# Finer start-up: first adjacency unit and first x batch loaded, transposed and masked in halves, with a new row layout for batch 0

A Trainium2 kernel in raw Bass, reviewed for correctness before it was run.

## The reference

~~~python
import numpy as np
import jax
import jax.numpy as jnp
def _softmax(x, axis=-1):
    return jax.nn.softmax(x, axis=axis)
def _gelu(x):
    return jax.nn.gelu(x, approximate=True)
def _silu(x):
    return jax.nn.silu(x)
def _sigmoid(x):
    return jax.nn.sigmoid(x)
def _layernorm(x, axis=-1, eps=1e-05):
    m = jnp.mean(x, axis=axis, keepdims=True)
    v = jnp.var(x, axis=axis, keepdims=True)
    return (x - m) / jnp.sqrt(v + eps)
def _scatter_add(tgt, idx, src, axis=0):
    return tgt.at[idx].add(src)
def _segment_sum(src, seg, n):
    return jax.ops.segment_sum(src, seg, n)
kernel_name = 'mk_adj_resnorm_d1_adj_r2_bf5a75'
def setup_inputs(seed: int=0):
    np.random.seed(seed)
    _w = jnp.asarray
    def _rec_inputs():
        import jax
        import jax.numpy as jnp
        _gk = jax.random.key(seed)
        x = -0.0002928 + 1 * jax.random.normal(jax.random.fold_in(_gk, 1), (8, 1024, 128), jnp.float32)
        _a = jax.random.bernoulli(jax.random.fold_in(_gk, 2), 0.0078125, (8, 1024, 1024))
        _a = jnp.logical_or(_a, jnp.swapaxes(_a, -1, -2))
        _a = jnp.logical_or(_a, jnp.eye(1024, dtype=bool))
        adj = _a.astype(jnp.int32)
        return (x, adj)
    x, adj = _rec_inputs()
    def _L0_gnn_setup():
        import jax, jax.numpy as jnp
        import numpy as np
        B, N, D_IN, D_OUT, R = (8, 1024, 128, 128, 4)
        key = jax.random.key(seed)
        k1, k2, k3, k4 = jax.random.split(key, 4)
        x = jax.random.normal(k1, (B, N, D_IN), dtype=jnp.float32)
        adj = jnp.zeros((1,), dtype=jnp.float32)
        relation = jax.random.randint(k2, (B, N, N), 0, R + 1, dtype=jnp.int32)
        weight = jax.random.normal(k3, (R, D_IN, D_OUT), dtype=jnp.float32) * 0.05
        bias = jax.random.normal(k4, (D_OUT,), dtype=jnp.float32) * 0.05
        return {'x': x, 'adj': adj, 'relation': relation, 'weight': weight, 'bias': bias}
    _L0_gnn_all = _L0_gnn_setup()
    _L0_gnn_in = {k: v for k, v in _L0_gnn_all.items() if k in ('adj', 'weight', 'bias')}
    del _L0_gnn_all
    return {'x': x, 'adj': adj, 'L0_gnn_adj': _L0_gnn_in['adj'], 'L0_gnn_weight': _L0_gnn_in['weight'], 'L0_gnn_bias': _L0_gnn_in['bias']}
def reference(x, adj, L0_gnn_adj, L0_gnn_weight, L0_gnn_bias):
    import jax
    import jax.numpy as jnp
    def _L0_gnn_ref(x, adj, relation, weight, bias):
        import jax, jax.numpy as jnp
        import numpy as np
        B, N, D_IN, D_OUT, R = (8, 1024, 128, 128, 4)
        rel_ids = jnp.arange(1, weight.shape[0] + 1, dtype=relation.dtype)
        masks = (relation[None] == rel_ids[:, None, None, None]).astype(x.dtype)
        h = jnp.einsum('rbnm,bmd->rbnd', masks, x)
        y = jnp.einsum('rbnd,rdo->bno', h, weight)
        return y + bias
    x = _layernorm(x + _L0_gnn_ref(x, L0_gnn_adj, adj, L0_gnn_weight, L0_gnn_bias), axis=-1)
    return x
_drawn_inputs = setup_inputs
def setup_inputs(seed=0):
    import zlib
    import numpy as np
    out = dict(_drawn_inputs(seed))
    spreads = {}
    factors = {'L0_gnn_bias': 2.706}
    for name, (base, spread) in spreads.items():
        noise = np.random.default_rng([zlib.crc32(name.encode()), seed]).standard_normal(out[name].shape)
        drawn = base * np.exp(spread * noise) if base else spread * noise
        out[name] = jnp.asarray(drawn.astype(out[name].dtype))
    for name, factor in factors.items():
        out[name] = (out[name] * factor).astype(out[name].dtype)
    return out
~~~

## The kernel before

This version passed the check below.

~~~python
from contextlib import ExitStack
import concourse.bass as bass
from concourse import mybir
P = 128
FP32 = mybir.dt.float32
BF16 = mybir.dt.bfloat16
FP16 = mybir.dt.float16
INT32 = mybir.dt.int32
UINT16 = mybir.dt.uint16
ALU = mybir.AluOpType
ACT = mybir.ActivationFunctionType
AX = mybir.AxisListType
EPS = 1e-5
LEAST = 2.0 ** -3
MOST = 2.0 ** 15
class Group:
    def __init__(self, b, first, count, index, place):
        self.b, self.first, self.count, self.index, self.place = b, first, count, index, place
        self.bank = index % 2
        self.units = range(first, first + count)
        self.us = slice(first, first + count)
        self.cols = slice(first * P, (first + count) * P)
class Rows:
    def __init__(self, b, first, count, index):
        self.b, self.first, self.count, self.index = b, first, count, index
        self.units = range(first, first + count)
        self.us = slice(first, first + count)
def adj_resnorm_kernel(nc, x, adj, weight, bias, out):
    B, N, D = x.shape
    R = weight.shape[0]
    J = N // P
    EARLY = 2
    HALF = J // 2
    PAIRS = J // 2
    GU = 4
    T_BANKS = 4
    ADJ_SLOTS = 3
    assert J == 8 and R > 1 and B >= 4 and D == P
    def step(b):
        return J if b < EARLY else 2
    def rows_of(tensor, b, first, count):
        S = step(b)
        view = tensor[b].rearrange("(k p s) d -> p k s d", p=P, s=S)
        k, s = divmod(first, S)
        if count >= S:
            return view[:, k:k + count // S, :, :]
        return view[:, k, s:s + count, :]
    def units_of(tile, b, first, count):
        part = tile[:, first:first + count, :]
        return part.rearrange("p (k s) d -> p k s d", s=step(b)) if count >= step(b) else part
    def split(b):
        if b == 0:
            return [(0, 1), (1, 1), (2, 2), (4, 2), (6, 2)]
        if b == 1:
            return [(0, 2), (2, 2), (4, 2), (6, 2)]
        return [(0, 4), (4, 2), (6, 1), (7, 1)] if b == B - 1 else [(0, 4), (4, 4)]
    groups = []
    for b in range(B):
        for place, (first, count) in enumerate(split(b)):
            groups.append(Group(b, first, count, len(groups), place))
    sets = [Rows(b, 0, J, b) for b in range(B - 1)] + [Rows(B - 1, 0, 4, B - 1), Rows(B - 1, 4, 4, B)]
    LAST = len(groups) - 4
    def last_group_of(b):
        return max(g.index for g in groups if g.b == b)
    def group_of(b, u):
        return [g.index for g in groups if g.b == b and u in g.units][0]
    def ends_batch(g):
        return g.index == last_group_of(g.b)
    def coming_after(g):
        return range(GU, J) if g.index == LAST else groups[g.index + 1].units
    def unit_no(b, u):
        return J * b + u
    def pair_no(b, k):
        return PAIRS * b + k
    def alone(b, u):
        return b == 0 or (b == 1 and u < 2)
    def loads_of(b, k):
        return 16 * len([c for c in range(b % ADJ_SLOTS, b + 1, ADJ_SLOTS) if not alone(c, 2 * k)])
    def pairs_checked_by(g):
        first = [1, 2, 2, 3, 4, 5, 6, 7, 8, 11, 13]
        if g.index < len(first):
            return first[g.index]
        return min(PAIRS * (g.b + 1) + (2 if ends_batch(g) else 0), PAIRS * B)
    ctx = ExitStack()
    with ctx:
        def sb(name, shape, dt):
            return ctx.enter_context(nc.sbuf_tensor(name, shape, dt))
        def pb(name, shape, dt):
            return ctx.enter_context(nc.psum_tensor(name, shape, dt))
        def sem(name):
            return ctx.enter_context(nc.semaphore(name))
        ident = sb("ident", [P, P], BF16)
        ones = sb("ones", [P, 1], FP32)
        row_of_ones = sb("row_of_ones", [1, P], FP32)
        bias_row = sb("bias_row", [1, D], FP32)
        minus = sb("minus", [P, 1], FP32)
        eps = sb("eps", [P, 1], FP32)
        bias_sb = sb("bias_sb", [P, D], FP32)
        w_sb = sb("w_sb", [P, R, D], FP32)
        adj_sb = sb("adj_sb", [P, ADJ_SLOTS, J, N], INT32)
        junk = sb("junk", [P, 2, 2, N], BF16)
        mask_t = sb("mask_t", [P, 2, J, N], BF16)
        x_sb = sb("x_sb", [P, B, J, D], FP32)
        x_hi = sb("x_hi", [P, 2, J, D], FP16)
        x_lo = sb("x_lo", [P, 2, J, D], FP16)
        row_max = sb("row_max", [P, B, J], FP32)
        h_all = sb("h_all", [P, R, GU * P], FP32)
        rows = x_sb
        stats = sb("stats", [P, J, 6], FP32)
        moments = sb("moments", [P, B, J, 2], FP32)
        std = sb("std", [P, J], FP32)
        first_guess = sb("first_guess", [P, J], FP32)
        once, twice = (sb(name, [P, J], FP32) for name in ("once", "twice"))
        sixteenth, product, better, minus_mean = (sb(name, [P, J], FP32) for name in
                                                  ("sixteenth", "product", "better", "minus_mean"))
        rstd = sb("rstd", [P, B, J], FP32)
        shift = sb("shift", [P, B, J], FP32)
        squares = sb("squares", [P, B * PAIRS], FP32)
        odd = sb("odd", [P, 3], FP32)
        high = sb("high", [P, 1], FP32)
        worst = sb("worst", [P, 1], FP32)
        found = sb("found", [P, 1], FP32)
        again = sb("again", [1, 1], INT32)
        ids_t = [pb(f"ids_t{n}", [P, J, P], BF16) for n in range(T_BANKS)]
        h_ps = [pb(f"h_ps{n}", [P, GU * P], FP32) for n in range(2)]
        y_ps = pb("y_ps", [P, GU, D], FP32)
        small = pb("small", [P, 4, J], FP32)
        guess, square, whole, inverse = (small[:, n, :] for n in range(4))
        mean, variance = moments[:, :, :, 0], moments[:, :, :, 1]
        def y_of(g):
            if g.index <= LAST:
                return y_ps
            return ids_t[g.index - LAST][:, :, :].bitcast(FP32).rearrange("p j q -> p (j q)").rearrange("p (n d) -> p n d", d=D)
        s_w = sem("weights_loaded")
        s_bias = sem("bias_loaded")
        s_spread = sem("bias_spread")
        s_biased = sem("bias_ready")
        s_unit = [[sem(f"unit_loaded{b}{u}") if alone(b, u) else None for u in range(J)] for b in range(EARLY)]
        s_x = [sem(f"x_loaded{b}") for b in range(B)]
        s_adj = [[sem(f"adj_loaded{slot}{k}") for k in range(PAIRS)] for slot in range(ADJ_SLOTS)]
        s_out = sem("rows_stored")
        s_last = sem("last_rows_stored")
        s_zero = sem("ident_zeroed")
        s_ident = sem("ident_ready")
        s_const = sem("constants_ready")
        s_still = sem("zeros_ready")
        s_tr = sem("units_transposed")
        s_mask = sem("units_masked")
        s_check = sem("pairs_checked")
        s_hi0, s_lo0 = sem("half_of_first_hi_ready"), sem("half_of_first_lo_ready")
        s_hi = sem("hi_ready")
        s_lo = sem("lo_ready")
        s_rm = sem("row_maxima_ready")
        s_xb = sem("xb_ready")
        s_prod = sem("groups_multiplied")
        s_h = sem("h_copied")
        s_y = sem("groups_projected")
        s_sum = sem("groups_summed")
        s_var = sem("variances_ready")
        s_std = sem("std_ready")
        s_guess = sem("guess_ready")
        s_rstd = sem("rstd_ready")
        s_rstd_last = sem("last_rstd_ready")
        s_norm = sem("rows_normalised")
        s_aside = sem("last_rows_normalised_by_act")
        s_done = sem("last_rows_normalised_by_dve")
        s_found = sem("found_ready")
        s_count = sem("count_ready")
        s_again = sem("again_ready")
        s_entered = sem("second_pass_entered")
        g_w = sem("g_weights_loaded")
        g_x = sem("g_x_loaded")
        g_adj = [sem(f"g_adj_loaded{n}") for n in range(PAIRS)]
        g_out, g_batch = sem("g_rows_stored"), sem("g_batches_stored")
        g_hi, g_rest, g_mid, g_lo, g_xb = (sem(f"g_{n}_ready") for n in ("hi", "rest", "mid", "lo", "xb"))
        g_cast, g_tr, g_mask = sem("g_units_cast"), sem("g_units_transposed"), sem("g_units_masked")
        g_prod, g_h, g_y = sem("g_products_done"), sem("g_h_copied"), sem("g_projected")
        g_sum, g_stats, g_var = sem("g_summed"), sem("g_stats"), sem("g_var")
        g_std, g_norm = sem("g_std"), sem("g_normalised")
        g_root = [sem(f"g_root{n}") for n in range(4)]
        NG = 2
        ids = adj_sb[:, 1, 0:4, :].bitcast(BF16).rearrange("p a (c j q) -> p (a c) j q", j=J, q=P)
        xb = adj_sb[:, 2, 0:2, :].bitcast(FP32).rearrange("p t (j d) -> p t j d", d=D)
        parts = [x_hi[:, 0].bitcast(BF16), x_hi[:, 1].bitcast(BF16), x_lo[:, 0].bitcast(BF16)]
        rest = xb[:, 1]
        masks = mask_t[:, 0]
        S = J
        x_v, adj_v, out_v = (t.rearrange("b (p s) d -> b p s d", s=S) for t in (x, adj, out))
        def halves(t, n):
            return t[..., n * GU * P:(n + 1) * GU * P]
        def wait_for_stores(engine):
            engine.wait_ge(s_out, 16 * (B - 1))
            engine.wait_ge(s_last, 16 * len(sets[B - 1:]))
        def wait_for_rstd(engine, r):
            engine.wait_ge(s_rstd_last if r.index == B else s_rstd, 1 if r.index == B else r.index + 1)
        def second_pass(engine, program):
            engine.wait_ge(s_again, 1)
            with engine.If(engine.value_load(again[0:1, 0:1], min_val=0, max_val=P) > 0):
                engine.drain()
                wait_for_stores(engine)
                engine.sem_inc(s_entered, 1)
                engine.wait_ge(s_entered, 5)
                program(engine)
        def second_sp(sp):
            sp.dma_start(w_sb[:, 1:R, :], weight[1:R].rearrange("r d o -> d r o")).then_inc(g_w, 16)
            with sp.Fori(0, B) as b:
                sp.dma_start(x_sb[:, 0], x_v[b]).then_inc(g_x, 16)
                for k in range(PAIRS):
                    sp.dma_start(adj_sb[:, 0, 2 * k:2 * k + 2, :], adj_v[b, :, 2 * k:2 * k + 2, :]).then_inc(g_adj[k], 16)
                for g in range(NG):
                    sp.wait_ge(g_norm, NG * b + g + 1)
                    sp.dma_start(out_v[b, :, g * GU:(g + 1) * GU, :], rows[:, 1, g * GU:(g + 1) * GU, :]).then_inc(g_out, 16)
                sp.wait_ge(g_out, 16 * NG * (b + 1))
                sp.sem_inc(g_batch, 1)
        def second_pool(pool):
            with pool.Fori(0, B) as b:
                pool.wait_ge(g_x, 16 * (b + 1))
                nc.gpsimd.tensor_tensor(xb[:, 0], x_sb[:, 0],
                                        bias_sb[:, :].unsqueeze(1).to_broadcast([P, J, D]),
                                        ALU.add).then_inc(g_xb, 1)
        def second_act(act):
            with act.Fori(0, B) as b:
                for u in range(J):
                    act.wait_ge(g_adj[u // 2], 16 * (b + 1))
                    nc.scalar.activation(ids[:, u].rearrange("p (k s) q -> p k s q", s=S),
                                         adj_sb[:, 0, u, :].rearrange("p (k q s) -> p k s q", q=P, s=S),
                                         ACT.Relu).then_inc(g_cast, 1)
                act.wait_ge(g_x, 16 * (b + 1))
                nc.scalar.activation(parts[0], x_sb[:, 0], ACT.Copy).then_inc(g_hi, 1)
                for g in range(NG):
                    for r in range(R):
                        done = R * (NG * b + g) + r
                        act.wait_ge(g_prod, done + 1)
                        nc.scalar.activation(h_all[:, r, :], h_ps[r % 2][:, :], ACT.Copy).then_inc(g_h, 1)
                    act.wait_ge(g_var, NG * b + g + 1)
                    us = slice(g * GU, (g + 1) * GU)
                    nc.scalar.activation(std[:, us], variance[:, 0, us], ACT.Sqrt, scale=0.25,
                                         bias=eps[:, 0:1]).then_inc(g_std, 1)
        def second_pe(pe):
            pe.wait_ge(g_w, 16)
            with pe.Fori(0, B) as b:
                for g in range(NG):
                    for n in range(GU):
                        pe.wait_ge(g_cast, J * b + GU * g + n + 1)
                        if g:
                            pe.wait_ge(g_mask, R * GU * (NG * b + g))
                        for j in range(J):
                            last = nc.tensor.transpose(ids_t[n][:, j, :], ids[:, g * GU + n, j, :], ident[:, :])
                        last.then_inc(g_tr, 1)
                    pe.wait_ge(g_hi, b + 1)
                    pe.wait_ge(g_lo, b + 1)
                    for r in range(R):
                        done = R * (NG * b + g) + r
                        pe.wait_ge(g_mask, GU * (done + 1))
                        if r >= 2:
                            pe.wait_ge(g_h, done - 1)
                        for j in range(J):
                            for n, part in enumerate(parts):
                                last = nc.tensor.matmul(
                                    h_ps[r % 2][:, :], part[:, j, :], halves(masks[:, j, :], r % 2),
                                    start=(j == 0 and n == 0), stop=(j == J - 1 and n == len(parts) - 1))
                        last.then_inc(g_prod, 1)
                    pe.wait_ge(g_h, R * (NG * b + g + 1))
                    for n in range(GU):
                        for r in range(R):
                            last = nc.tensor.matmul(y_ps[:, n, :], h_all[:, r, n * P:(n + 1) * P],
                                                    w_sb[:, r, :], start=(r == 0), stop=(r == R - 1))
                    last.then_inc(g_y, 1)
        def second_dve(dve):
            with dve.Fori(0, B) as b:
                dve.wait_ge(g_hi, b + 1)
                nc.vector.tensor_tensor(rest, x_sb[:, 0], parts[0], ALU.subtract).then_inc(g_rest, 1)
                dve.wait_ge(g_rest, b + 1)
                nc.vector.tensor_copy(parts[1], rest).then_inc(g_mid, 1)
                dve.wait_ge(g_mid, b + 1)
                nc.vector.tensor_tensor(parts[2], rest, parts[1], ALU.subtract).then_inc(g_lo, 1)
                for g in range(NG):
                    us = slice(g * GU, (g + 1) * GU)
                    for r in range(R):
                        if r >= 2:
                            dve.wait_ge(g_prod, R * (NG * b + g) + r - 1)
                        for n in range(GU):
                            dve.wait_ge(g_tr, J * b + GU * g + n + 1)
                            at = (r % 2 * GU + n) * P
                            nc.vector.tensor_scalar(masks[:, :, at:at + P], ids_t[n][:, :, :], float(r + 1),
                                                    None, ALU.is_equal).then_inc(g_mask, 1)
                    dve.wait_ge(g_xb, b + 1)
                    dve.wait_ge(g_y, NG * b + g + 1)
                    nc.vector.tensor_tensor(rows[:, 1, us, :], y_ps[:, :, :], xb[:, 0, us, :], ALU.add).then_inc(g_sum, 1)
                    dve.wait_ge(g_sum, NG * b + g + 1)
                    for u in range(g * GU, (g + 1) * GU):
                        last = nc.vector.bn_stats(stats[:, u, :], rows[:, 1, u, :])
                    last.then_inc(g_stats, 1)
                    dve.wait_ge(g_stats, NG * b + g + 1)
                    nc.vector.memset(square[:, us], 0.0)
                    for u in range(g * GU, (g + 1) * GU):
                        last = nc.vector.bn_aggr(moments[:, 0, u, :], stats[:, u, :])
                    last.then_inc(g_var, 1)
                    dve.wait_ge(g_std, NG * b + g + 1)
                    nc.vector.reciprocal(guess[:, us], std[:, us]).then_inc(g_root[0], 1)
                    dve.wait_ge(g_root[0], NG * b + g + 1)
                    nc.vector.scalar_tensor_tensor(out=square[:, us], in0=variance[:, 0, us], scalar=EPS,
                                                   in1=guess[:, us], op0=ALU.add, op1=ALU.mult).then_inc(g_root[1], 1)
                    dve.wait_ge(g_root[1], NG * b + g + 1)
                    nc.vector.scalar_tensor_tensor(out=whole[:, us], in0=square[:, us], scalar=0.25,
                                                   in1=std[:, us], op0=ALU.mult, op1=ALU.add).then_inc(g_root[2], 1)
                    dve.wait_ge(g_root[2], NG * b + g + 1)
                    nc.vector.reciprocal(rstd[:, 0, us], whole[:, us]).then_inc(g_root[3], 1)
                    dve.wait_ge(g_root[3], NG * b + g + 1)
                    for u in range(g * GU, (g + 1) * GU):
                        last = nc.vector.tensor_scalar(rows[:, 1, u, :], rows[:, 1, u, :], mean[:, 0, u:u + 1],
                                                       rstd[:, 0, u:u + 1], ALU.subtract, ALU.mult)
                    last.then_inc(g_norm, 1)
        block = ctx.enter_context(nc.Block(no_gpsimd_drain=True))
        @block.sync
        def _(sp):
            def load_x(b):
                sp.dma_start(units_of(x_sb[:, b], b, 0, J), rows_of(x, b, 0, J)).then_inc(s_x[b], 16)
            def load_unit(b, u):
                sp.dma_start(adj_sb[:, b, u:u + 1, :], rows_of(adj, b, u, 1)).then_inc(s_unit[b][u], 16)
            def load_adj(b, k):
                slot = b % ADJ_SLOTS
                if b >= ADJ_SLOTS:
                    sp.wait_ge(s_tr, unit_no(b - ADJ_SLOTS, 2 * k + 1) + 1)
                    sp.wait_ge(s_check, pair_no(b - ADJ_SLOTS, k) + 1)
                sp.dma_start(units_of(adj_sb[:, slot], b, 2 * k, 2), rows_of(adj, b, 2 * k, 2)).then_inc(s_adj[slot][k], 16)
            def store(r, signal):
                sp.dma_start(rows_of(out, r.b, r.first, r.count),
                             units_of(rows[:, r.b], r.b, r.first, r.count)).then_inc(signal, 16)
            load_unit(0, 0)
            load_unit(0, 1)
            sp.dma_start(w_sb[:, 0, :], weight[0]).then_inc(s_w, 16)
            for u in range(2, J):
                load_unit(0, u)
            load_unit(1, 0)
            load_x(1)
            load_unit(1, 1)
            for k in range(1, PAIRS):
                load_adj(1, k)
            load_x(2)
            for b in range(EARLY, B):
                for k in range(PAIRS):
                    load_adj(b, k)
                if b + 1 < B:
                    load_x(b + 1)
            for r in sets:
                sp.wait_ge(s_norm, r.index + 1)
                if r.index >= B - 2:
                    sp.wait_ge(s_aside, r.index - (B - 3))
                if r.index == B:
                    sp.wait_ge(s_done, 1)
                store(r, s_last if r.index > B - 2 else s_out)
            second_pass(sp, second_sp)
            wait_for_stores(sp)
        @block.gpsimd
        def _(pool):
            nc.gpsimd.memset(ident[:, :], 0.0).then_inc(s_zero, 1)
            pool.wait_ge(s_zero, 1)
            nc.gpsimd.affine_select(out=ident[:, :], in_=ident[:, :], compare_op=ALU.not_equal, fill=1.0,
                                    base=0, pattern=[[-1, P]], channel_multiplier=1).then_inc(s_ident, 1)
            def split_lo(b):
                pool.wait_ge(s_hi, b + 1)
                if b >= 2:
                    pool.wait_ge(s_prod, last_group_of(b - 2) + 1)
                nc.gpsimd.tensor_tensor(x_lo[:, b % 2], x_sb[:, b], x_hi[:, b % 2],
                                        ALU.subtract).then_inc(s_lo, 1)
            def add_bias(b):
                pool.wait_ge(s_lo, b + 1)
                nc.gpsimd.tensor_tensor(x_sb[:, b], x_sb[:, b],
                                        bias_sb[:, :].unsqueeze(1).to_broadcast([P, J, D]),
                                        ALU.add).then_inc(s_xb, 1)
            s_six, s_gg, s_vgg, s_better, s_root = (sem(n) for n in ("sixteenth_ready", "first_product", "second_product",
                                                                     "factor_ready", "pool_root_ready"))
            def roots(r):
                slot = r.b
                pool.wait_ge(s_var, r.index + 1)
                nc.gpsimd.tensor_scalar(sixteenth[:, r.us], variance[:, slot, r.us], EPS, -1.0 / 16.0,
                                        ALU.add, ALU.mult)
                nc.gpsimd.tensor_scalar(minus_mean[:, r.us], mean[:, slot, r.us], -1.0, None, ALU.mult).then_inc(s_six, 1)
                pool.wait_ge(s_six, r.index + 1)
                pool.wait_ge(s_guess, r.index + 1)
                nc.gpsimd.tensor_tensor(product[:, r.us], sixteenth[:, r.us], first_guess[:, r.us],
                                        ALU.mult).then_inc(s_gg, 1)
                pool.wait_ge(s_gg, r.index + 1)
                nc.gpsimd.tensor_tensor(better[:, r.us], product[:, r.us], first_guess[:, r.us],
                                        ALU.mult).then_inc(s_vgg, 1)
                pool.wait_ge(s_vgg, r.index + 1)
                nc.gpsimd.tensor_scalar(product[:, r.us], better[:, r.us], 0.75, None, ALU.add).then_inc(s_better, 1)
                pool.wait_ge(s_better, r.index + 1)
                nc.gpsimd.tensor_tensor(rstd[:, slot, r.us], product[:, r.us], first_guess[:, r.us],
                                        ALU.mult).then_inc(s_root, 1)
                pool.wait_ge(s_root, r.index + 1)
                nc.gpsimd.tensor_tensor(shift[:, slot, r.us], minus_mean[:, r.us], rstd[:, slot, r.us],
                                        ALU.mult).then_inc(s_rstd, 1)
            def normalise(r, units):
                wait_for_rstd(pool, r)
                slot = r.b
                for u in units:
                    last = nc.gpsimd.tensor_scalar(rows[:, slot, u, :], rows[:, slot, u, :], rstd[:, slot, u:u + 1],
                                                   shift[:, slot, u:u + 1], ALU.mult, ALU.add)
                last.then_inc(s_norm, 1)
            pool.wait_ge(s_biased, 1)
            add_bias(0)
            for b in range(B - 1):
                split_lo(b + 1)
                if b >= 1:
                    roots(sets[b - 1])
                    normalise(sets[b - 1], sets[b - 1].units)
                add_bias(b + 1)
            full, ra, rb = sets[B - 2:]
            roots(full)
            normalise(full, full.units[:4])
            roots(ra)
            normalise(ra, ra.units[:2])
            normalise(rb, rb.units[:1])
            second_pass(pool, second_pool)
        @block.scalar
        def _(act):
            def check(b, k):
                slot = b % ADJ_SLOTS
                at = pair_no(b, k)
                if alone(b, 2 * k):
                    act.wait_ge(s_unit[b][2 * k], 16)
                    act.wait_ge(s_unit[b][2 * k + 1], 16)
                else:
                    act.wait_ge(s_adj[slot][k], loads_of(b, k))
                if at >= 2:
                    act.wait_ge(s_check, at - 1)
                nc.scalar.activation(junk[:, at % 2], adj_sb[:, slot, 2 * k:2 * k + 2, :], ACT.Square,
                                     scale=2.0, bias=minus[:, 0:1],
                                     accum_out=squares[:, at:at + 1]).then_inc(s_check, 1)
            def split_hi(b, js, signal):
                act.wait_ge(s_x[b], 16)
                if b >= 2:
                    act.wait_ge(s_prod, last_group_of(b - 2) + 1)
                    act.wait_ge(s_rm, b - 1)
                nc.scalar.activation(x_hi[:, b % 2, js], x_sb[:, b, js], ACT.Copy).then_inc(signal, 1)
            def copy_h(g):
                act.wait_ge(s_prod, g.index + 1)
                nc.scalar.activation(h_all[:, g.bank, 0:g.count * P], h_ps[g.bank][:, 0:g.count * P], ACT.Copy).then_inc(s_h, 1)
            def root(r):
                act.wait_ge(s_var, r.index + 1)
                nc.scalar.activation(std[:, r.us], variance[:, r.b, r.us], ACT.Sqrt, scale=0.25,
                                     bias=eps[:, 0:1]).then_inc(s_std, 1)
            def normalise(r, units):
                wait_for_rstd(act, r)
                for u in units:
                    last = nc.scalar.activation(rows[:, r.b, u, :], rows[:, r.b, u, :], ACT.Identity,
                                                bias=shift[:, r.b, u:u + 1], scale=rstd[:, r.b, u:u + 1])
                return last
            act.dma_start(units_of(x_sb[:, 0], 0, 0, J), rows_of(x, 0, 0, J)).then_inc(s_x[0], 16)
            act.dma_start(bias_row[:, :], bias.rearrange("(a d) -> a d", a=1)).then_inc(s_bias, 16)
            act.preload_act_table(ACT.Sqrt)
            split_hi(0, slice(0, HALF), s_hi0)
            split_hi(0, slice(HALF, J), s_hi)
            act.wait_ge(s_spread, 1)
            nc.scalar.activation(bias_sb[:, :], y_ps[:, 0, :], ACT.Copy).then_inc(s_biased, 1)
            act.wait_ge(s_const, 1)
            check(0, 0)
            for g in groups[1:LAST]:
                b = g.b
                copy_h(groups[g.index - 1])
                if ends_batch(g):
                    split_hi(b + 1, slice(0, J), s_hi)
                todo = range(pairs_checked_by(groups[g.index - 1]), pairs_checked_by(g))
                for n, at in enumerate(todo):
                    check(at // PAIRS, at % PAIRS)
                    q = groups[g.index - 2] if g.index >= 2 else None
                    if n == 0 and q and ends_batch(q):
                        root(sets[q.b])
            a, c, e, d = groups[LAST:]
            copy_h(groups[LAST - 1])
            for at in range(pairs_checked_by(groups[LAST - 1]), pairs_checked_by(a)):
                check(a.b, at % PAIRS)
            copy_h(a)
            full, ra, rb = sets[B - 2:]
            root(full)
            copy_h(c)
            normalise(full, full.units[4:5])
            copy_h(e)
            root(ra)
            normalise(full, full.units[5:7])
            copy_h(d)
            normalise(full, full.units[7:]).then_inc(s_aside, 1)
            root(rb)
            normalise(ra, ra.units[2:]).then_inc(s_aside, 1)
            normalise(rb, rb.units[1:2]).then_inc(s_aside, 1)
            second_pass(act, second_act)
        @block.tensor
        def _(pe):
            def transpose_unit(b, u):
                slot = b % ADJ_SLOTS
                if alone(b, u):
                    pe.wait_ge(s_unit[b][u], 16)
                elif u % 2 == 0:
                    pe.wait_ge(s_adj[slot][u // 2], loads_of(b, u // 2))
                bank = ids_t[u % T_BANKS]
                if unit_no(b, u) >= T_BANKS:
                    pe.wait_ge(s_mask, unit_no(b, u) - T_BANKS + 1)
                words = adj_sb[:, slot, u, :].bitcast(BF16).rearrange("p (k q s t) -> p k s t q", q=P, s=step(b), t=2)
                for j in range(J):
                    last = nc.tensor.transpose(bank[:, j, :], words[:, j // step(b), j % step(b), 0, :], ident[:, :])
                last.then_inc(s_tr, 1)
            def products(g, n, of):
                todo = [(j, part) for part in (x_hi, x_lo) for j in range(J)]
                lo, hi = len(todo) * n // of, len(todo) * (n + 1) // of
                if n == 0:
                    pe.wait_ge(s_mask, unit_no(g.b, g.units[-1]) + 1)
                    if g.index:
                        pe.wait_ge(s_hi, g.b + 1)
                    if g.index >= 2:
                        pe.wait_ge(s_h, g.index - 1)
                if lo <= J < hi and g.index:
                    pe.wait_ge(s_lo, g.b + 1)
                for j, part in todo[lo:hi]:
                    if g.index == 0 and j % HALF == 0:
                        pe.wait_ge(((s_hi0, s_hi) if part is x_hi else (s_lo0, s_lo))[j // HALF], 1)
                    last = nc.tensor.matmul(h_ps[g.bank][:, 0:g.count * P], part[:, g.b % 2, j, :],
                                            mask_t[:, g.b % 2, j, g.cols], start=(j == 0 and part is x_hi),
                                            stop=(j == J - 1 and part is x_lo))
                if hi == len(todo):
                    last.then_inc(s_prod, 1)
            def project(g):
                pe.wait_ge(s_h, g.index + 1)
                if g.index == 0:
                    pe.wait_ge(s_w, 16)
                    pe.wait_ge(s_biased, 1)
                elif g.index <= LAST:
                    pe.wait_ge(s_sum, g.index)
                for n in range(g.count):
                    last = nc.tensor.matmul(y_of(g)[:, n, :], h_all[:, g.bank, n * P:(n + 1) * P], w_sb[:, 0, :],
                                            start=True, stop=True)
                last.then_inc(s_y, 1)
            def idle_turns(n):
                for _ in range(n):
                    nc.tensor.matmul(h_ps[1][:, :], mask_t[:, 1, 0, 0:P], mask_t[:, 1, 0, 0:GU * P], start=True, stop=True)
            pe.wait_ge(s_still, 1)
            idle_turns(9)
            pe.wait_ge(s_ident, 1)
            transpose_unit(0, 0)
            pe.wait_ge(s_const, 1)
            pe.wait_ge(s_bias, 16)
            nc.tensor.matmul(y_ps[:, 0, :], row_of_ones[:, :], bias_row[:, :], start=True, stop=True).then_inc(s_spread, 1)
            idle_turns(2)
            g = groups[0]
            products(g, 0, 2)
            transpose_unit(0, 1)
            products(g, 1, 2)
            g = groups[1]
            products(g, 0, 2)
            transpose_unit(0, 2)
            project(groups[0])
            products(g, 1, 2)
            transpose_unit(0, 3)
            for g in groups[2:LAST + 1]:
                coming = coming_after(g)
                for n, u in enumerate(coming):
                    transpose_unit(groups[g.index + 1].b, u)
                    if n == (len(coming) - 1 if g.index < LAST else 1):
                        project(groups[g.index - 1])
                    products(g, n, len(coming))
            a, c, e, d = groups[LAST:]
            products(c, 0, 2)
            project(a)
            products(c, 1, 2)
            products(e, 0, 1)
            project(c)
            products(d, 0, 1)
            project(e)
            pe.wait_ge(s_found, 1)
            nc.tensor.matmul(ids_t[0][0:1, 0, 0:2].bitcast(FP32), found[:, :], ones[:, :],
                             start=True, stop=True).then_inc(s_count, 1)
            project(d)
            second_pass(pe, second_pe)
        @block.vector
        def _(dve):
            s_odd, s_high = (sem(n) for n in ("odd_ready", "high_ready"))
            s_st = sem("stats_ready")
            s_worst = sem("worst_ready")
            s_n = [sem(f"root{n}") for n in range(4)]
            def row_maxima(b):
                dve.wait_ge(s_hi, b + 1)
                nc.vector.tensor_reduce(row_max[:, b, :], x_hi[:, b % 2], AX.X, ALU.max,
                                        apply_absolute_value=True).then_inc(s_rm, 1)
            def mask_unit(b, u):
                dve.wait_ge(s_tr, unit_no(b, u) + 1)
                if b >= 2:
                    dve.wait_ge(s_prod, group_of(b - 2, u) + 1)
                nc.vector.tensor_scalar(mask_t[:, b % 2, :, u * P:(u + 1) * P], ids_t[u % T_BANKS][:, :, :].bitcast(UINT16),
                                        1.0, None, ALU.mult).then_inc(s_mask, 1)
            def sum_rows(g):
                dve.wait_ge(s_y, g.index + 1)
                dve.wait_ge(s_xb, g.b + 1)
                nc.vector.tensor_tensor(rows[:, g.b, g.us, :], y_of(g)[:, 0:g.count, :],
                                        x_sb[:, g.b, g.us, :], ALU.add).then_inc(s_sum, 1)
            def statistics(g):
                dve.wait_ge(s_sum, g.index + 1)
                for u in g.units:
                    last = nc.vector.bn_stats(stats[:, u, :], rows[:, g.b, u, :])
                last.then_inc(s_st, 1)
            def combine(r, g, units):
                dve.wait_ge(s_st, g.index + 1)
                for u in units:
                    last = nc.vector.bn_aggr(moments[:, r.b, u, :], stats[:, u, :])
                if units[-1] == r.units[-1]:
                    last.then_inc(s_var, 1)
            def offer_guess(r):
                dve.wait_ge(s_std, r.index + 1)
                if r.index:
                    dve.wait_ge(s_rstd, r.index)
                nc.vector.reciprocal(first_guess[:, r.us], std[:, r.us]).then_inc(s_guess, 1)
            def invert(r):
                dve.wait_ge(s_std, r.index + 1)
                nc.vector.reciprocal(guess[:, r.us], std[:, r.us]).then_inc(s_n[0], 1)
            def times_guess(r):
                dve.wait_ge(s_n[0], 1)
                nc.vector.scalar_tensor_tensor(out=once[:, r.us], in0=variance[:, r.b, r.us], scalar=EPS,
                                               in1=guess[:, r.us], op0=ALU.add, op1=ALU.mult).then_inc(s_n[1], 1)
            def times_guess_again(r):
                dve.wait_ge(s_n[1], 1)
                nc.vector.scalar_tensor_tensor(out=twice[:, r.us], in0=once[:, r.us], scalar=-1.0 / 16.0,
                                               in1=guess[:, r.us], op0=ALU.mult, op1=ALU.mult).then_inc(s_n[2], 1)
            def better_guess(r):
                dve.wait_ge(s_n[2], 1)
                nc.vector.scalar_tensor_tensor(out=rstd[:, r.b, r.us], in0=twice[:, r.us], scalar=0.75,
                                               in1=guess[:, r.us], op0=ALU.add, op1=ALU.mult).then_inc(s_n[3], 1)
            def shift_rows(r):
                dve.wait_ge(s_n[3], 1)
                nc.vector.scalar_tensor_tensor(out=shift[:, r.b, r.us], in0=mean[:, r.b, r.us], scalar=-1.0,
                                               in1=rstd[:, r.b, r.us], op0=ALU.mult, op1=ALU.mult).then_inc(s_rstd_last, 1)
            def normalise(r, units):
                wait_for_rstd(dve, r)
                slot = r.b
                for u in units:
                    last = nc.vector.tensor_scalar(rows[:, slot, u, :], rows[:, slot, u, :], mean[:, slot, u:u + 1],
                                                   rstd[:, slot, u:u + 1], ALU.subtract, ALU.mult)
                last.then_inc(s_done, 1)
            def split_lo(b, js, hi, lo):
                dve.wait_ge(hi, 1)
                nc.vector.tensor_tensor(x_lo[:, b % 2, js], x_sb[:, b, js], x_hi[:, b % 2, js],
                                        ALU.subtract).then_inc(lo, 1)
            def find_far():
                dve.wait_ge(s_rm, B)
                nc.vector.tensor_reduce(odd[:, 0:1], row_max[:, :, :], AX.XY, ALU.max).then_inc(s_odd, 1)
                nc.vector.tensor_reduce(odd[:, 1:2], row_max[:, :, :], AX.XY, ALU.min).then_inc(s_odd, 1)
                dve.wait_ge(s_odd, 2)
                nc.vector.tensor_scalar(high[:, :], odd[:, 0:1], MOST, None, ALU.is_ge).then_inc(s_high, 1)
                dve.wait_ge(s_high, 1)
                nc.vector.scalar_tensor_tensor(out=worst[:, :], in0=odd[:, 1:2], scalar=LEAST, in1=high[:, :],
                                               op0=ALU.is_lt, op1=ALU.max).then_inc(s_worst, 1)
            def find():
                dve.wait_ge(s_check, B * PAIRS)
                nc.vector.tensor_reduce(odd[:, 2:3], squares[:, :], AX.X, ALU.max).then_inc(s_odd, 1)
                dve.wait_ge(s_odd, 3)
                dve.wait_ge(s_worst, 1)
                nc.vector.scalar_tensor_tensor(out=found[:, :], in0=odd[:, 2:3], scalar=2.0 * N + 4.0, in1=worst[:, :],
                                               op0=ALU.is_gt, op1=ALU.max).then_inc(s_found, 1)
            nc.vector.memset(mask_t[:, 1, 0, 0:GU * P], 0.0).then_inc(s_still, 1)
            nc.vector.memset(eps[:, :], EPS / 4.0)
            nc.vector.memset(ones[:, :], 1.0)
            nc.vector.memset(row_of_ones[:, :], 1.0)
            nc.vector.memset(minus[:, :], -1.0).then_inc(s_const, 1)
            mask_unit(0, 0)
            split_lo(0, slice(0, HALF), s_hi0, s_lo0)
            split_lo(0, slice(HALF, J), s_hi, s_lo)
            for g in groups[:LAST]:
                n = groups[g.index + 1]
                q = groups[g.index - 2] if g.index >= 2 else None
                r = sets[q.b] if q and ends_batch(q) else None
                if q:
                    sum_rows(q)
                mask_unit(n.b, n.units[0])
                if q:
                    statistics(q)
                if g.place == (3 if g.b == 0 else 0):
                    row_maxima(g.b)
                if n.count > 1:
                    mask_unit(n.b, n.units[1])
                if r:
                    combine(r, q, r.units)
                if n.count == GU:
                    mask_unit(n.b, n.units[2])
                if n.count == GU:
                    mask_unit(n.b, n.units[3])
                if r:
                    offer_guess(r)
            last, a, c, e, d = groups[LAST - 1:]
            r, ra, rb = sets[B - 2:]
            q = groups[LAST - 2]
            sum_rows(q)
            mask_unit(a.b, GU)
            statistics(q)
            row_maxima(a.b)
            mask_unit(a.b, GU + 1)
            sum_rows(last)
            statistics(last)
            mask_unit(a.b, GU + 2)
            combine(r, last, r.units)
            mask_unit(a.b, GU + 3)
            find_far()
            find()
            offer_guess(r)
            sum_rows(a)
            statistics(a)
            combine(ra, a, ra.units)
            sum_rows(c)
            offer_guess(ra)
            statistics(c)
            combine(rb, c, c.units)
            for g in (e, d):
                sum_rows(g)
                statistics(g)
            combine(rb, d, range(J - 2, J))
            dve.wait_ge(s_count, 1)
            nc.vector.tensor_copy(again[:, :], ids_t[0][0:1, 0, 0:2].bitcast(FP32)).then_inc(s_again, 1)
            for part in (invert, times_guess, times_guess_again, better_guess, shift_rows):
                part(rb)
            normalise(rb, rb.units[2:])
            second_pass(dve, second_dve)
def kernel(x, adj, L0_gnn_adj, L0_gnn_weight, L0_gnn_bias):
    import numpy as np
    import concourse.bacc as bacc
    from concourse.bass_utils import run_bass_kernel_spmd
    nc = bacc.Bacc("TRN2", target_bir_lowering=False, num_devices=1)
    arrays = {"x": np.ascontiguousarray(x), "adj": np.ascontiguousarray(adj),
              "weight": np.ascontiguousarray(L0_gnn_weight), "bias": np.ascontiguousarray(L0_gnn_bias)}
    args = [nc.dram_tensor(name, a.shape, mybir.dt.from_np(a.dtype), kind="ExternalInput").ap()
            for name, a in arrays.items()]
    out = nc.dram_tensor("out", arrays["x"].shape, FP32, kind="ExternalOutput").ap()
    adj_resnorm_kernel(nc, *args, out)
    return run_bass_kernel_spmd(nc, [arrays], core_ids=[0]).results[0]["out"]
~~~

## The change

The change shortens the wait before the first real matmul. Batch 0 now uses a row step of four, so the first four contraction blocks of `x` and of each adjacency row are contiguous halves in DRAM. Each half of the first adjacency unit and of the first `x` batch has its own DMA and semaphore. The tensor engine transposes the two halves into separate PSUM banks, so the vector engine can mask one half while the other is still arriving, and the group 0 products start on the half that is ready.

~~~diff
--- before.py
+++ after.py
@@ -36,9 +36,9 @@
     T_BANKS = 4
     ADJ_SLOTS = 3
     assert J == 8 and R > 1 and B >= 4 and D == P
     def step(b):
-        return J if b < EARLY else 2
+        return (HALF, J)[b] if b < EARLY else 2
     def rows_of(tensor, b, first, count):
         S = step(b)
         view = tensor[b].rearrange("(k p s) d -> p k s d", p=P, s=S)
         k, s = divmod(first, S)
@@ -135,8 +135,11 @@
         s_bias = sem("bias_loaded")
         s_spread = sem("bias_spread")
         s_biased = sem("bias_ready")
         s_unit = [[sem(f"unit_loaded{b}{u}") if alone(b, u) else None for u in range(J)] for b in range(EARLY)]
+        s_u0 = [sem(f"half_of_first_unit_loaded{n}") for n in range(2)]
+        s_x0 = [sem(f"half_of_first_x_loaded{n}") for n in range(2)]
+        s_tr0, s_mask0 = sem("half_of_first_unit_transposed"), sem("half_of_first_unit_masked")
         s_x = [sem(f"x_loaded{b}") for b in range(B)]
         s_adj = [[sem(f"adj_loaded{slot}{k}") for k in range(PAIRS)] for slot in range(ADJ_SLOTS)]
         s_out = sem("rows_stored")
         s_last = sem("last_rows_stored")
@@ -326,9 +329,11 @@
                 sp.dma_start(units_of(adj_sb[:, slot], b, 2 * k, 2), rows_of(adj, b, 2 * k, 2)).then_inc(s_adj[slot][k], 16)
             def store(r, signal):
                 sp.dma_start(rows_of(out, r.b, r.first, r.count),
                              units_of(rows[:, r.b], r.b, r.first, r.count)).then_inc(signal, 16)
-            load_unit(0, 0)
+            for n in range(2):
+                cols = slice(n * N // 2, (n + 1) * N // 2)
+                sp.dma_start(adj_sb[:, 0, 0:1, cols], rows_of(adj, 0, 0, 1)[:, :, cols]).then_inc(s_u0[n], 16)
             load_unit(0, 1)
             sp.dma_start(w_sb[:, 0, :], weight[0]).then_inc(s_w, 16)
             for u in range(2, J):
                 load_unit(0, u)
@@ -418,20 +423,24 @@
         def _(act):
             def check(b, k):
                 slot = b % ADJ_SLOTS
                 at = pair_no(b, k)
+                if b == 0 and k == 0:
+                    act.wait_ge(s_u0[0], 16)
+                    act.wait_ge(s_u0[1], 16)
+                elif alone(b, 2 * k):
+                    act.wait_ge(s_unit[b][2 * k], 16)
                 if alone(b, 2 * k):
-                    act.wait_ge(s_unit[b][2 * k], 16)
                     act.wait_ge(s_unit[b][2 * k + 1], 16)
                 else:
                     act.wait_ge(s_adj[slot][k], loads_of(b, k))
                 if at >= 2:
                     act.wait_ge(s_check, at - 1)
                 nc.scalar.activation(junk[:, at % 2], adj_sb[:, slot, 2 * k:2 * k + 2, :], ACT.Square,
                                      scale=2.0, bias=minus[:, 0:1],
                                      accum_out=squares[:, at:at + 1]).then_inc(s_check, 1)
-            def split_hi(b, js, signal):
-                act.wait_ge(s_x[b], 16)
+            def split_hi(b, js, loaded, signal):
+                act.wait_ge(loaded, 16)
                 if b >= 2:
                     act.wait_ge(s_prod, last_group_of(b - 2) + 1)
                     act.wait_ge(s_rm, b - 1)
                 nc.scalar.activation(x_hi[:, b % 2, js], x_sb[:, b, js], ACT.Copy).then_inc(signal, 1)
@@ -447,22 +456,23 @@
                 for u in units:
                     last = nc.scalar.activation(rows[:, r.b, u, :], rows[:, r.b, u, :], ACT.Identity,
                                                 bias=shift[:, r.b, u:u + 1], scale=rstd[:, r.b, u:u + 1])
                 return last
-            act.dma_start(units_of(x_sb[:, 0], 0, 0, J), rows_of(x, 0, 0, J)).then_inc(s_x[0], 16)
+            for n in range(2):
+                act.dma_start(units_of(x_sb[:, 0], 0, n * HALF, HALF), rows_of(x, 0, n * HALF, HALF)).then_inc(s_x0[n], 16)
             act.dma_start(bias_row[:, :], bias.rearrange("(a d) -> a d", a=1)).then_inc(s_bias, 16)
             act.preload_act_table(ACT.Sqrt)
-            split_hi(0, slice(0, HALF), s_hi0)
-            split_hi(0, slice(HALF, J), s_hi)
+            split_hi(0, slice(0, HALF), s_x0[0], s_hi0)
+            split_hi(0, slice(HALF, J), s_x0[1], s_hi)
             act.wait_ge(s_spread, 1)
             nc.scalar.activation(bias_sb[:, :], y_ps[:, 0, :], ACT.Copy).then_inc(s_biased, 1)
             act.wait_ge(s_const, 1)
             check(0, 0)
             for g in groups[1:LAST]:
                 b = g.b
                 copy_h(groups[g.index - 1])
                 if ends_batch(g):
-                    split_hi(b + 1, slice(0, J), s_hi)
+                    split_hi(b + 1, slice(0, J), s_x[b + 1], s_hi)
                 todo = range(pairs_checked_by(groups[g.index - 1]), pairs_checked_by(g))
                 for n, at in enumerate(todo):
                     check(at // PAIRS, at % PAIRS)
                     q = groups[g.index - 2] if g.index >= 2 else None
@@ -489,31 +499,40 @@
         @block.tensor
         def _(pe):
             def transpose_unit(b, u):
                 slot = b % ADJ_SLOTS
-                if alone(b, u):
+                first = b == 0 and u == 0
+                if first:
+                    pe.wait_ge(s_u0[0], 16)
+                elif alone(b, u):
                     pe.wait_ge(s_unit[b][u], 16)
                 elif u % 2 == 0:
                     pe.wait_ge(s_adj[slot][u // 2], loads_of(b, u // 2))
                 bank = ids_t[u % T_BANKS]
                 if unit_no(b, u) >= T_BANKS:
                     pe.wait_ge(s_mask, unit_no(b, u) - T_BANKS + 1)
                 words = adj_sb[:, slot, u, :].bitcast(BF16).rearrange("p (k q s t) -> p k s t q", q=P, s=step(b), t=2)
                 for j in range(J):
+                    if first and j == HALF:
+                        last.then_inc(s_tr0, 1)
+                        pe.wait_ge(s_u0[1], 16)
+                        bank = ids_t[T_BANKS - 1]
                     last = nc.tensor.transpose(bank[:, j, :], words[:, j // step(b), j % step(b), 0, :], ident[:, :])
                 last.then_inc(s_tr, 1)
             def products(g, n, of):
                 todo = [(j, part) for part in (x_hi, x_lo) for j in range(J)]
                 lo, hi = len(todo) * n // of, len(todo) * (n + 1) // of
                 if n == 0:
-                    pe.wait_ge(s_mask, unit_no(g.b, g.units[-1]) + 1)
                     if g.index:
+                        pe.wait_ge(s_mask, unit_no(g.b, g.units[-1]) + 1)
                         pe.wait_ge(s_hi, g.b + 1)
                     if g.index >= 2:
                         pe.wait_ge(s_h, g.index - 1)
                 if lo <= J < hi and g.index:
                     pe.wait_ge(s_lo, g.b + 1)
                 for j, part in todo[lo:hi]:
+                    if g.index == 0 and part is x_hi and j % HALF == 0:
+                        pe.wait_ge((s_mask0, s_mask)[j // HALF], 1)
                     if g.index == 0 and j % HALF == 0:
                         pe.wait_ge(((s_hi0, s_hi) if part is x_hi else (s_lo0, s_lo))[j // HALF], 1)
                     last = nc.tensor.matmul(h_ps[g.bank][:, 0:g.count * P], part[:, g.b % 2, j, :],
                                             mask_t[:, g.b % 2, j, g.cols], start=(j == 0 and part is x_hi),
@@ -534,15 +553,15 @@
             def idle_turns(n):
                 for _ in range(n):
                     nc.tensor.matmul(h_ps[1][:, :], mask_t[:, 1, 0, 0:P], mask_t[:, 1, 0, 0:GU * P], start=True, stop=True)
             pe.wait_ge(s_still, 1)
-            idle_turns(9)
+            idle_turns(7)
             pe.wait_ge(s_ident, 1)
             transpose_unit(0, 0)
+            idle_turns(1)
             pe.wait_ge(s_const, 1)
             pe.wait_ge(s_bias, 16)
             nc.tensor.matmul(y_ps[:, 0, :], row_of_ones[:, :], bias_row[:, :], start=True, stop=True).then_inc(s_spread, 1)
-            idle_turns(2)
             g = groups[0]
             products(g, 0, 2)
             transpose_unit(0, 1)
             products(g, 1, 2)
@@ -581,8 +600,14 @@
             def row_maxima(b):
                 dve.wait_ge(s_hi, b + 1)
                 nc.vector.tensor_reduce(row_max[:, b, :], x_hi[:, b % 2], AX.X, ALU.max,
                                         apply_absolute_value=True).then_inc(s_rm, 1)
+            def mask_first_unit():
+                for js, bank, transposed, masked in ((slice(0, HALF), 0, s_tr0, s_mask0),
+                                                     (slice(HALF, J), T_BANKS - 1, s_tr, s_mask)):
+                    dve.wait_ge(transposed, 1)
+                    nc.vector.tensor_scalar(mask_t[:, 0, js, 0:P], ids_t[bank][:, js, :].bitcast(UINT16),
+                                            1.0, None, ALU.mult).then_inc(masked, 1)
             def mask_unit(b, u):
                 dve.wait_ge(s_tr, unit_no(b, u) + 1)
                 if b >= 2:
                     dve.wait_ge(s_prod, group_of(b - 2, u) + 1)
@@ -659,9 +684,9 @@
             nc.vector.memset(eps[:, :], EPS / 4.0)
             nc.vector.memset(ones[:, :], 1.0)
             nc.vector.memset(row_of_ones[:, :], 1.0)
             nc.vector.memset(minus[:, :], -1.0).then_inc(s_const, 1)
-            mask_unit(0, 0)
+            mask_first_unit()
             split_lo(0, slice(0, HALF), s_hi0, s_lo0)
             split_lo(0, slice(HALF, J), s_hi, s_lo)
             for g in groups[:LAST]:
                 n = groups[g.index + 1]
~~~

## The check

The check is the build for the chip, then a run in the instruction-level simulator with its race detector on. The run must end, and the outputs must be finite and agree with the reference within bounds. The ways it can end:

A. it passes
B. a data race: two accesses to the same memory (SBUF, PSUM or DRAM) that nothing orders, a PSUM bank conflict among them
C. a semaphore race: a wait that different increments can meet, or an increment or clear that is not ordered with a wait and can change what the wait sees
D. deadlock or hang: instructions wait on each other for ever, whether the build finds the cycle, the simulator stops, or the run times out
E. NaN or inf turns up in an output or on the way
F. wrong values: finite, but they differ from the reference by more than the check allows
G. a read of memory that was never written or still holds another tile's data, or an access out of bounds
H. the build refuses the kernel: no space, an operand or instruction that the hardware rules do not allow, or a check of the builder such as low-precision accumulation
I. the chip stops the program with an error

## The review, before the run

**Layout of batch 0.** `step(0)` is now 4.
- `rows_of` maps unit `u = 4k + s`, partition `p` to row `512k + 4p + s`.
- In `transpose_unit`, `"p (k q s t) -> p k s t q"` with `s=4` gives k=2. Block `j` takes columns `512(j//4) + 4q + j%4`, which matches the rows in `x_sb` unit `j`.
- Blocks 0–3 lie in columns 0–511 and blocks 4–7 in 512–1023, exactly the two `cols` slices.
- The store of set 0 has count 8 ≥ 4, so both sides become `[P,2,4,D]`.
- Each half of `x` is `[P,1,4,D]` on both sides. Each half of the first adjacency unit is `[P,1,512]` on both sides.
- The second pass uses its own `S = J` views throughout.

**Least trusted place: PSUM bank 3 used early.** The second half of unit 0 goes to `ids_t[T_BANKS - 1]`, which DVE then reads. Unit 3 later overwrites that bank, and `transpose_unit(0, 3)` has no mask wait because `unit_no` is 3 < 4.
- The order has to come from elsewhere. `products(g, 0, 2)` for group 0 runs `x_hi` with j = 0..7, and at j = 4 it waits `s_mask` ≥ 1.
- That increment is the completion of DVE's read of bank 3. PE passes this wait before transposing unit 1, hence before unit 3.
- Unit 4 reuses bank 0 after `s_mask` ≥ 1. DVE's read of bank 0 came earlier on DVE, and PE has also waited for `s_mask0`.
- While DVE reads bank 0, PE writes bank 3, `h_ps[1]` and `y_ps`. All are separate banks, so there is no collision.

**Unwritten PSUM.** `mask_first_unit` reads blocks 0–3 of bank 0 and blocks 4–7 of bank 3, exactly what PE wrote. The `s_tr0` increment is on block 3's transpose and `s_tr` is on block 7's.

**Counts.** `s_tr` and `s_mask` still rise once for unit 0, so every later `unit_no + 1` threshold holds. `s_tr0` and `s_mask0` rise once and are waited at 1. Each `s_u0[n]` and `s_x0[n]` has one DMA of 16 and waits of 16, so no two DMAs share a count.

**Removed waits.**
- Nothing waits on `s_x[0]` or `s_unit[0][0]` any more. `check(0, 0)` waits both `s_u0` entries and then `s_unit[0][1]`.
- All three `split_hi` calls pass `loaded`, and the general one reaches only `s_x[1]`..`s_x[7]`.
- Group 0 no longer waits for the whole mask in `n == 0`. Its per-half waits cover j = 0 and j = 4, and the `x_lo` pass comes after both.

**x buffers.** DVE `split_lo` reads half 0 after `s_hi0` and half 1 after `s_hi`, and ACT issued each only after the matching load. Pool's `add_bias(0)` overwrites `x_sb[:, 0]` only after `s_lo` ≥ 1, which is DVE's second split.

**Slot reuse.** `load_adj(3, 0)` waits `s_tr` ≥ 2 and `s_check` ≥ 1. These cover both half transposes, unit 1 and the ACT check.

**Idle matmuls.** All of them still precede `products(groups[1])` on `h_ps[1]`. `mask_t[:, 1]` is overwritten only after `s_tr` ≥ 9.

**Deadlock.** PE needs only loads, constants and `s_ident` to reach `s_spread`. ACT needs only the `x` halves before its wait on `s_spread`. DVE needs `s_tr0` and `s_tr`, which PE signals before it waits on any mask. No cycle exists.

**Build.** Six semaphores are added to roughly 106, against the 256 on the core per the Trainium skill's overview, of which some are reserved. No SBUF or PSUM is added. Operand kinds match those already used.

**Numerics.** Only the order of summation in batch 0 changes. The 0/1 check sums to 2048 against 2052 whatever the layout, so the second pass stays off.

Chances: A 94%, B 2%, C 1%, D 1%, E 0%, F 1%, G 0.5%, H 0.5%, I 0%.

Forecast: A

## The result

The version passed the check. It also gave the right result on a Trainium2 chip.

## An earlier try

An earlier version of this change failed with a data race:

~~~text
PsumBankConflict: PSUM bank conflict (core 0): PE WRITE(ids_t0) and the earlier DVE READ(ids_t0) both use PSUM bank 0, partitions 0-31, and nothing orders them: the earlier instruction is DVE instruction #6 and engine PE is only synchronized with DVE instructions through #1. Two engines may not access one 2048-byte PSUM bank within the same 32-partition quadrant at the same time, reads included and whether or not their bytes overlap (here partitions 0-127 on DVE and 0-127 on PE): the bank is one single-ported RAM per partition and the hardware does not arbitrate. On trn2 the NEFF runs to completion and NRT reports TRAINIUM_NC_ERROR_TYPE_PSUM_COLLISION (NRT_EXEC_COMPLETED_WITH_ERR, code 1004), a colliding read can return corrupted data and a colliding Activation or DVE write is mostly dropped; measured for every pairing of a PE write, an Activation read or write and a DVE read or write in one block, clean across quadrants and across banks. Order the two with a semaphore wait, or put them on different banks. (neuron-cc's scheduler fences such pairs, in a pass concourse does not run; Tile serializes the accesses to each PSUM bank.)
[cut]
~~~

From that version to this one:

~~~diff
--- before.py
+++ after.py
@@ -515,6 +515,7 @@
                     if first and j == HALF:
                         last.then_inc(s_tr0, 1)
                         pe.wait_ge(s_u0[1], 16)
+                        bank = ids_t[T_BANKS - 1]
                     last = nc.tensor.transpose(bank[:, j, :], words[:, j // step(b), j % step(b), 0, :], ident[:, :])
                 last.then_inc(s_tr, 1)
             def products(g, n, of):
@@ -601,9 +602,10 @@
                 nc.vector.tensor_reduce(row_max[:, b, :], x_hi[:, b % 2], AX.X, ALU.max,
                                         apply_absolute_value=True).then_inc(s_rm, 1)
             def mask_first_unit():
-                for js, transposed, masked in ((slice(0, HALF), s_tr0, s_mask0), (slice(HALF, J), s_tr, s_mask)):
+                for js, bank, transposed, masked in ((slice(0, HALF), 0, s_tr0, s_mask0),
+                                                     (slice(HALF, J), T_BANKS - 1, s_tr, s_mask)):
                     dve.wait_ge(transposed, 1)
-                    nc.vector.tensor_scalar(mask_t[:, 0, js, 0:P], ids_t[0][:, js, :].bitcast(UINT16),
+                    nc.vector.tensor_scalar(mask_t[:, 0, js, 0:P], ids_t[bank][:, js, :].bitcast(UINT16),
                                             1.0, None, ALU.mult).then_inc(masked, 1)
             def mask_unit(b, u):
                 dve.wait_ge(s_tr, unit_no(b, u) + 1)
~~~

## Which parts matter

Each of these was run through the same check:

- the change without its part at lines 493 to 510 (from `if alone(b, u):`) of the kernel before: deadlocked ("DeadlockException: Deadlock detected! / simulate(): machine quiescent with 31 timeline(s) still parked — deadlock: /   core 0 I-2407: parked on SemWait { wait: SyncWait { sync_type: semaphore, id: 118, ant_name: Some("half_of_first_unit_transposed"), wait_mode: sem_ge_imm, wait_value: Some(1), wait_reg: None }, receive_overhead_ns: 7 }")

## Why

**The overlap of PE and DVE on unit 0.** PE signals `last.then_inc(s_tr0, 1)` after block 3. It then waits only for a load, `pe.wait_ge(s_u0[1], 16)`, before transposing blocks 4 to 7. Meanwhile DVE may be reading blocks 0 to 3, and that overlap is the purpose of the change.

Nothing in this stretch makes PE wait for DVE, so the two engines must work on different banks. The line `bank = ids_t[T_BANKS - 1]` provides that, and `mask_first_unit` reads the same pair, banks 0 and 3.

The earlier try decides this point. Its second half stayed in `ids_t0`, and the race detector reported a PE write against a DVE read of bank 0. It said PE was synchronised with DVE only through #1.
- Counted from one, DVE's first instruction is the memset that raises `s_still`, which PE had waited for.
- The sixth is the first half-mask, after five memsets.
- The two halves use different columns of the bank, but the message says that overlap of bytes does not matter.

The diff from that version moves the second half to bank 3 on both engines and does nothing else.

**Bank 3 is borrowed from unit 3.** `transpose_unit(0, 3)` has no mask wait, since `if unit_no(b, u) >= T_BANKS:` is false for 3. The order comes from group 0. `products(g, 0, 2)` runs all eight `x_hi` blocks, and at j = 4 it waits for `s_mask` ≥ 1, which is DVE's completed read of bank 3. PE runs this before it transposes units 1, 2 and 3. Had unit 3's transpose been issued ahead of those products, nothing printed would have ordered it against DVE's read (not run).

**Bank 0 and unit 4.** The old wait, `s_mask` ≥ 1, now marks the read of bank 3. PE has also passed `s_mask0` ≥ 1 at j = 0, which marks the read of bank 0.

**The halves must really be halves.** `(HALF, J)[b]` gives batch 0 a step of four. Block j then takes columns `512(j//4) + 4q + j%4`, so blocks 0 to 3 need only the first 512 columns. With the old step of eight, block j takes columns `8q + j`. The first four transposes would then read columns guarded by `s_u0[1]`, which has not yet been waited for (not run). The loads, transposes and stores of the first pass all derive the layout from `step(b)`, so they agree.

**Every new wait has its increment.** The run with one part left out restores the old code from the adjacency wait in `transpose_unit` to the `s_hi` wait in `products`.
- In it, DVE waits in `mask_first_unit` on `s_tr0`, but PE's only `s_tr0` increment was in the omitted part.
- PE comes earlier in the chain. It would wait on `s_unit[0][0]`, which no DMA raises any more, because the load now signals `s_u0`.
- DVE therefore waits for a signal that nobody sends, rather than in a cycle.
- The message shows the parked wait on `half_of_first_unit_transposed`. PE's place is read from the code.

**What is not settled.** No run isolates the bank 3 reuse, the moved `s_mask` wait, the layout change or the number of idle matmuls. Each of these rests on reading, plus the pass of the whole version. The omitted part spans several edits, so its deadlock does not test them one by one.

## On a chip

This version gave the right result on a Trainium2 chip, so its values are settled for the runs made there; no timing is shown, so whether the start-up became faster is open. The fault of the earlier try can be real on a chip: by the tool message, when the two accesses collide the program runs to completion with code 1004, and a colliding read can return corrupted data. The earlier try is not shown running on a chip.

## The review in hindsight

The forecast was right. The deciding step was to name bank 3 as the least trusted place and to look for what orders DVE's early read against unit 3. The review saw that `transpose_unit(0, 3)` has no mask wait of its own, and found the order in the `s_mask` wait at j = 4 of group 0's first products.

The remark that PE writes bank 3 while DVE reads bank 0 covers the exact spot where the earlier try failed. The review took it as a matter of separate banks, which is the rule the tool message states. The deadlock paragraph, that PE signals `s_tr0` and `s_tr` before waiting on any mask, is consistent with the run in which the increment of `s_tr0` was missing. The list of removed waits closed the other half of that risk, a wait left on `s_unit[0][0]` or `s_x[0]`.

The review holds no real flaw.

## What to carry to other kernels

When one PSUM tile is split so that one engine reads the first part while another writes the second, disjoint columns are not enough. The parts need different banks, different 32-partition quadrants, or a semaphore between them.

A bank borrowed early must be checked against its next owner, above all where the usual reuse wait is skipped for the first few tiles.

When a signal is split or renamed, move every wait and every increment together. A wait whose increment is gone parks its engine for ever.
